# A change to a kernel

A Trainium2 kernel in raw Bass. Each change is traced through the code before it is run; then its result is given, and at the end why.

## The inputs

The reference program's inputs, by name, type and shape:

~~~text
L0_attn_x: float32 [2, 1024, 256]
L0_attn_W_K: float32 [16, 128, 256]
L0_attn_W_Q: float32 [16, 128, 256]
L0_attn_W_V: float32 [16, 128, 256]
L0_attn_W_O: float32 [256, 2048]
L0_ffn_router_weight: float32 [32, 256]
L0_ffn_e_score_correction_bias: float32 [32]
L0_ffn_gate_proj: float32 [32, 128, 256]
L0_ffn_up_proj: float32 [32, 128, 256]
L0_ffn_down_proj: float32 [32, 256, 128]
L0_ffn_shared_gate: float32 [256, 256]
L0_ffn_shared_up: float32 [256, 256]
L0_ffn_shared_down: float32 [256, 256]
~~~

## The kernel

This version passes the check below. Parts that the changes do not touch are left out, as marked.

~~~python
import concourse.bass as bass
import numpy as np
from concourse import mybir
from contextlib import ExitStack
F32 = mybir.dt.float32
F32R = mybir.dt.float32r
BF16 = mybir.dt.bfloat16
ALU = mybir.AluOpType
ACT = mybir.ActivationFunctionType
AX = mybir.AxisListType
P = 128
B, S, D = 2, 1024, 256
H, DH = 16, 128
E, I, SI = 32, 128, 256
G, TOPG, TOPK = 8, 4, 8
SCALE = 2.5
EPS = 1e-5
MASKED = 1.0e30
NEVER = -3.0e38
ND = D // P
NT = S // P
NQ = 512
NC = S // NQ
BC = NQ // P
PAIRS = H // 2
EX = E + SI // I
PAIR = """
# ... lines 28 to 32 left out
START = """
# ... lines 34 to 36 left out
MIDDLE = """
# ... lines 38 to 43 left out
ROUTE = """
# ... lines 45 to 50 left out
LAST = """
# ... lines 52 to 56 left out
def items(order):
    return [(w[0], *(int(i) for i in w[1:].split(".")), *([0] * ("." not in w))) for w in order.split()]
PROJ = [(1, "q", 0), (1, "k", 0), (1, "q", 1), (1, "k", 1),
        (0, "q", 0), (0, "k", 0), (0, "q", 1), (0, "k", 1)] + [(None, "v", n) for n in range(NT // 2)]
NX = len(PROJ)
X_OWN = 4
WARM = 52
ROWS = 2 * NT
TRS = 2 * (BC + NT)
BANKED = TRS + 2 * 2 * NC
NP = B * PAIRS
STATS, APPLY = 2 * BC + 1, BC + 4
TILES = 96
PT = TILES // 2
WORD = 16
BIG = 16384.0
GU = 2 * ND * I
RING, WC = 8, 2 * GU
PRE, WITH_PRE = 6, 5
PRE_LAST = EX - PRE * WITH_PRE
NEWTON = range(NC, B * NC + 2)
NS = B * NT
NTASK = NS + B * PT
LEAD, DEALT_BEHIND = 4, (26, 34, 42, 50)
NSH = SI // I
TAIL = 36
COMBINE = NT + PT + 6
LAST_ROUTED = NT + B * PT - 1
BY_DVE = 5
BY_PE = NT - BY_DVE
ADDS = NT * TOPK + BY_DVE * TOPK
YQ, XQ, GATHERS = 4, 4, 60
SCATTER_FROM, GATHER_FROM = 15, 15 + NT * TOPK // 2
def dealt():
    shared = [("s", 0, i) for i in range(NT)]
    result = shared[:LEAD]
    del shared[:LEAD]
    for u in range(B * PT):
        result.append(("m", *divmod(u, PT)))
        if u in DEALT_BEHIND:
            result.append(shared.pop(0))
    return result + shared + [("s", 1, i) for i in range(NT)]
TASKS = dealt()
def is_rows(g):
    return g < NTASK and TASKS[g][0] == "m"
def routed_at(u):
    return TASKS.index(("m", *divmod(u, PT)))
def step_items(n):
    result = [("A", n + 2, 0)] * (n + 2 < NTASK) + [("E", n + 4, 0)] * is_rows(n + 4)
    return result + [("B", n + 1, 0)] * (n + 1 < NTASK) + [("C", n, 0)]
# ... lines 107 to 120 left out
def tail_items():
    result, late = [], [("F", 1, k * NT + t) for k in range(TOPK) for t in range(BY_DVE)]
    for n in range(TAIL, NTASK):
        if n >= LAST_ROUTED:
            result += late[:BY_DVE]
            del late[:BY_DVE]
        result += step_items(n)
        if n >= COMBINE and 2 * (n - COMBINE) < NT * TOPK:
            result += [("F", 0, 2 * (n - COMBINE)), ("F", 0, 2 * (n - COMBINE) + 1)]
        if n > LAST_ROUTED:
            result += [("D", t, n - LAST_ROUTED - 1) for t in range(BY_DVE, NT)]
    return result + late + [("S", t, 0) for t in range(BY_DVE, NT)]
def woven(order, extra):
    result = list(order)
    for n, item in reversed(list(enumerate(extra))):
        result.insert((n + 1) * len(order) // (len(extra) + 1), item)
    return result
START, PAIR, MIDDLE = items(START), items(PAIR), items(MIDDLE)
ROUTE, LAST = items(ROUTE), items(LAST) + after_attention()
SLOTS = woven(PAIR, [("G", 0, n) for n in range(10)] + [("K", 0, 0), ("Q", 0, 0)])
DISPATCH = woven(PAIR, [("K", 0, n) for n in range(1, 7)] + [("J", 0, 0), ("Z", 0, 0)]
                 + [("K", 0, n) for n in range(7, 19)])
def flat(t):
    return t[:, :, :].rearrange("p a b -> p (a b)")
def walk(order):
    count = {"TW": 0, "V": 0, "XYLMQJZ": 0}
    for kind, k, n in order:
        group = next((g for g in count if kind in g), None)
        yield kind, k, n, count.get(group)
        if group:
            count[group] += 1
def count_of(order, what):
    return next(m for *item, m in walk(order) if tuple(item) == what)
def t_count(k, n):
    return [0, BC, BC + NT, 2 * BC + NT][k] + n
def uses(order):
    return sum(kind in "XYLMQJZ" for kind, _, _ in order)
def runs():
    result, x_before = [], uses(START)
    for first, end, order in [(0, PAIRS - 1, PAIR), (PAIRS - 1, PAIRS, MIDDLE), (PAIRS, PAIRS + 1, ROUTE),
                              (PAIRS + 1, PAIRS + 2, SLOTS), (PAIRS + 2, PAIRS + 3, DISPATCH),
                              (PAIRS + 3, NP - 1, PAIR),
                              (NP - 1, NP, LAST)]:
        result.append((first, end, order, x_before))
        x_before += (end - first) * uses(order)
    return result
RUNS = runs()
X_ROUTE, X_SLOTS, X_DISPATCH, X_LAST = RUNS[2][3], RUNS[3][3], RUNS[4][3], RUNS[-1][3]
def each_pair(engine, pair, unroll_from=NP, loop_to=NP):
    for first, end, order, x_before in RUNS:
        b = first // PAIRS
        if end - first == 1 or first >= unroll_from:
            for p in range(first, end):
                pair(b, p, order, (p - first) * NX + x_before)
        else:
            with engine.Fori(first, min(end, loop_to) if first < loop_to else end) as p:
                pair(b, p, order, (p - first) * NX + x_before)
            for p in range(loop_to, end) if first < loop_to else ():
                pair(b, p, order, (p - first) * NX + x_before)
def pow_count(q):
    return sum(5 if n in NEWTON else 1 for n in range(q))
def apply_count(q):
    return sum(BC if n in NEWTON else APPLY for n in range(q))
def norm_of(order, half):
    return half + B * NC if order in (ROUTE, LAST) else half
def gathered(i):
    return i % NT, i // NT
def scored(k):
    return ((k + 1) // 2) % 2, (k + 1) % 2, k == 3
def width(r):
    return P * (r + 1)
def first_column(r):
    return P if width(r) == NQ + P else 0
def key_cuts(r):
    cut = NQ - first_column(r)
    return [(0, min(cut, max(width(r), 2 * P)))] + [(cut, width(r))] * (width(r) > cut)
def layer(nc, x, w_a, w_b, w_o, router, bias, experts, out):
    with ExitStack() as ctx:
        build(nc, ctx, x, w_a, w_b, w_o, router, bias, experts, out)
def build(nc, ctx, x, w_a, w_b, w_o, router, bias, experts, out):
    def sb(name, shape, dt=F32, until=ctx):
        return until.enter_context(nc.sbuf_tensor(name, shape, dt))
    def sem(name):
        return ctx.enter_context(nc.semaphore("s_" + name))
    ws = nc.dram_tensor("ws", [EX, P, 2 * GU], F32, kind="Internal").ap()
    xs = [nc.dram_tensor(f"xs_{b}", [TILES * P, D], F32, kind="Internal").ap() for b in range(B)]
    acc = sb("acc", [P, B * NT, D])
    xT_hi = sb("xT_hi", [P, ND, B * S], F32R)
# ... lines 209 to 213 left out
    var, inv = sb("var", [P, 2, BC]), sb("inv", [P, 2, BC])
    tmp, tmp2, scale = sb("tmp", [P, 2, BC]), sb("tmp2", [P, 2, BC]), sb("scale", [P, 2, BC])
    raw_a, a_hi, a_lo = sb("raw_a", [P, 1024]), sb("a_hi", [P, 1024], F32R), sb("a_lo", [P, 1024], F32R)
    raw_b = sb("raw_b", [P, 512])
    neg_max = sb("neg_max", [P, NT])
    row_sum, inv_sum = sb("row_sum", [P, NC, BC]), sb("inv_sum", [P, NC, BC])
    rw, bias_bc = sb("router_w", [P, ND, E]), sb("bias_bc", [P, E])
    rw_hi, rw_lo = sb("router_hi", [P, ND, E], F32R), sb("router_lo", [P, ND, E], F32R)
# ... lines 222 to 236 left out
    need = [sb(f"need{b}", [1, TOPK], mybir.dt.int32) for b in range(B)]
    owners = [sb(f"owners{b}", [1, TILES // WORD], mybir.dt.int32) for b in range(B)]
    bit, gain = sb("bit", [1, TILES]), sb("gain", [1, TILES])
    bits = sb("bits", [1, TILES // WORD])
    ends = [sb(f"ends{b}", [1, E], mybir.dt.int32) for b in range(B)]
    called = [sb(f"called{b}", [1, E], mybir.dt.int32) for b in range(B)]
    expT_b1, counts_b1 = raw_a[0:E, :], raw_b[:, 0:(NT + 1) * E]
    with ExitStack() as attention:
        prob = [sb(f"prob{c}", [P, BC, NQ * (c + 1)], F32, attention) for c in range(NC)]
        pT_hi = [sb(f"pT_hi{n}", [P, NQ], F32R, attention) for n in range(3)]
        pT_lo = [sb(f"pT_lo{n}", [P, NQ], F32R, attention) for n in range(3)]
        split_to = [sb(f"split_to{n}", [P, 2 * GU], F32R, attention) for n in range(2)]
        raw = [sb(f"raw{n}", [P, GU], F32, attention) for n in range(2)]
        sb("above_raw", [P, 1312], F32, attention)
        v_hi = [sb(f"v_hi{a}", [P, NT, DH], F32R, attention) for a in range(2)]
        v_lo = [sb(f"v_lo{a}", [P, NT, DH], F32R, attention) for a in range(2)]
        v_raw = sb("v_raw", [P, NT, DH], F32, attention)
        q_hi = [sb(f"q_hi{a}", [P, S], F32R, attention) for a in range(2)]
        q_lo = [sb(f"q_lo{a}", [P, S], F32R, attention) for a in range(2)]
        k_hi = [sb(f"k_hi{a}", [P, S], F32R, attention) for a in range(2)]
        k_lo = [sb(f"k_lo{a}", [P, S], F32R, attention) for a in range(2)]
        b_hi, b_lo = [sb(w, [P, 512], F32R, attention) for w in ("b_hi", "b_lo")]
        raw_o = sb("raw_o", [P, 2, D], F32, attention)
        o_hi = [sb(f"o_hi{a}", [P, D], F32R, attention) for a in range(2)]
        o_lo = [sb(f"o_lo{a}", [P, D], F32R, attention) for a in range(2)]
        pL_hi, pL_lo = [sb(w, [P, 2 * P], F32R, attention) for w in ("pL_hi", "pL_lo")]
        z_hi, z_lo = [sb(w, [P, NQ], F32R, attention) for w in ("z_hi", "z_lo")]
    with ExitStack() as routing:
        sb("below_split", [P, 6 * S + 6 * NQ], F32, routing)
        room_b0 = [sb(f"room{n}", [P, S], F32, routing) for n in range(3)]
        counts_b0 = sb("counts", [P, (NT + 1) * E], F32, routing)
        expT_b0 = sb("expT", [E, S], F32, routing)
    ring_cols = sb("ring", [P, RING * WC], F32R)
    above_ring = sb("above_ring", [P, 4 * D])
    shared_gu = [sb(f"shared_gu{n}", [P, 2 * GU], F32R)[:, :] for n in range(NSH)]
    shared_down = [sb(f"shared_down{n}", [P, D])[:, :] for n in range(NSH)]
    down_cols = sb("ring_down", [P, RING * D])
    ring_down = [down_cols[:, n * D:(n + 1) * D] for n in range(RING)]
# ... lines 275 to 279 left out
    yg += [t[:, d, n * D:(n + 1) * D].bitcast(F32) for t in (xT_hi, xT_lo) for d in range(ND) for n in range(S // D)]
    yg += [t[:, n * D:(n + 1) * D] for t, count in ((later, 4), (above_ring, 4), (raw_a, 4)) for n in range(count)]
    yg += [xn[:, t, :] for t in range(NT)]
    xq = [sb(f"xq{n}", [P, 4, D])[:, :, :] for n in range(XQ)]
# ... lines 284 to 297 left out
    ps_s = [ctx.enter_context(nc.psum_tensor(f"ps_s{n}", [P, S], F32)) for n in range(2)]
    ps_t = [ctx.enter_context(nc.psum_tensor(f"ps_t{n}", [P, NQ], F32)) for n in range(2)]
    ps_z = ctx.enter_context(nc.psum_tensor("ps_z", [P, NQ], F32))
    ps_x = ctx.enter_context(nc.psum_tensor("ps_x", [P, NQ], F32))
# ... lines 302 to 306 left out
    s_const, s_load = sem("const"), [sem(f"load{n}") for n in range(B * NT // 2)]
# ... lines 308 to 310 left out
    s_stats, s_pow, s_apply = sem("stats"), sem("pow"), sem("apply")
    s_a, s_b, s_v1 = sem("split_a"), sem("split_b"), sem("split_v1")
    s_o = [sem(f"split_o{a}") for a in range(2)]
    s_pool = sem("pool_hi")
    s_scores, s_row, s_max, s_exp = sem("scores"), sem("row"), sem("max"), sem("exp")
    s_bank, s_hi, s_bank_free = sem("bank"), sem("pT_hi"), sem("bank_free")
    s_pv = sem("pv")
    s_x, s_x_hi, s_x_free = sem("x"), sem("x_hi"), sem("x_free")
    s_z_hi, s_z_lo = sem("z_hi"), sem("z_lo")
    s_inv = sem("inv_sum")
# ... lines 321 to 325 left out
    s_xq, s_xT, s_xs_hi, s_xs_lo = [sem(f"xq{n}") for n in range(XQ)], sem("xT"), sem("xs_hi"), sem("xs_lo")
    s_gu, s_silu, s_h = sem("gu"), sem("silu"), sem("h")
    s_hT, s_hT_out = sem("hT"), sem("hT_out")
    s_y, s_y_out, s_y_add = sem("y"), sem("y_out"), sem("y_add")
    s_y_shared, s_shared = sem("y_shared"), sem("shared")
    s_ys = [sem(f"ys{n}") for n in range(YQ)]
    s_yg, s_acc = [sem(f"yg{n}") for n in range(GATHERS)], sem("acc")
    s_diagonal, s_sum = sem("diagonal"), sem("sum")
    s_need = sem("need")
    s_out = [sem(f"out{b}") for b in range(B)]
    MAX0, EXP0, BANK0, PV0, X0, O0 = 2, 2, 2, 3, 1, 1
    WS0, YS0 = 16, 16
    CONSTS = 23 + WORD
    X_SCORES = [X0 + x_before + count_of(order, ("M", b, 0)) + 1
                for b, (order, x_before) in enumerate([(ROUTE, X_ROUTE), (LAST, X_LAST)])]
    X_RANKS = [X0 + x_before + count_of(order, ("Q", b, 0)) + 1
               for b, (order, x_before) in enumerate([(SLOTS, X_SLOTS), (LAST, X_LAST)])]
    X_NEED = [X0 + x_before + count_of(order, ("Z", b, 0)) + 1
              for b, (order, x_before) in enumerate([(DISPATCH, X_DISPATCH), (LAST, X_LAST)])]
    X_TOKENS = X0 + X_LAST + count_of(LAST, ("Y", 2 * NC - 1, ND - 1)) + 1
    def done(g):
        what, b, i = TASKS[g]
        return (s_y, 2 * (b * PT + i) + 2) if what == "m" else (s_y_shared, b * NT + i + 1)
    def y_done(b, t):
        return b * TILES + t
    def load_x(engine, n):
        b, t = divmod(2 * n, NT)
        engine.dma_start(acc[:, 2 * n:2 * n + 2, :],
                         x[b, t * P:(t + 2) * P, :].rearrange("(t p) d -> p t d", p=P))\
            .then_inc(s_load[n], 16)
    block = ctx.enter_context(nc.Block())
    @block.sync
    def _(sp):
# ... lines 359 to 362 left out
        for n in range(2):
            sp.dma_start(raw[n][:, 0:GU], experts[n][:, 0:GU]).then_inc(s_raw[n], 16)
            sp.sem_inc(s_ws[n], WS0)
        sp.wait_ge(s_const, CONSTS)
        def store_split(e, p, k, last):
            sp.wait_ge(s_pre, p * PRE + k + 1)
            sp.dma_start(ws[e], split_to[k % 2][:, 0:2 * GU].bitcast(F32)).then_inc(s_ws[k % 2], 16)
            if not last:
                sp.dma_start(raw[k % 2][:, 0:GU], experts[e + 2][:, 0:GU]).then_inc(s_raw[k % 2], 16)
        def pair(p, now, then, count, fill):
            sp.wait_ge(s_a, 2 * (p + 1))
            if then is not None:
# ... lines 375 to 401 left out
        def relay(b, place):
            sp.wait_ge(s_ring[place % RING if b == 0 else (-1 - place) % RING],
                       32 * (place // RING + (1 if b == 0 else E // RING)))
            sp.sem_inc(s_w, 1)
        def load(slot, which, wanted):
            sp.dma_start(ring[slot].bitcast(F32), ws[which], cond=wanted).then_inc(s_ring[slot], 16)
            sp.dma_start(ring_down[slot], experts[which][:, GU:], cond=wanted).then_inc(s_ring[slot], 16)
        def has_tokens(b, e):
            return sp.value_load(called[b][0:1, e:e + 1], min_val=0, max_val=1)
        def until_done(b, e):
            until = sp.value_load(ends[b][0:1, e:e + 1], min_val=0, max_val=TILES)
            sp.wait_ge(s_y, until + y_done(b, 0))
        sp.wait_ge(s_tables, 1)
        for n in range(NSH):
            sp.dma_start(shared_gu[n].bitcast(F32), ws[E + n]).then_inc(s_shared, 16)
            sp.dma_start(shared_down[n], experts[E + n][:, GU:]).then_inc(s_shared, 16)
        sp.wait_ge(s_pv, PV0 + NP * TRS)
        for e in range(E):
            wanted = has_tokens(0, e) if RING <= e < E - RING else None
# ... lines 421 to 446 left out
    def _(pool):
# ... lines 448 to 458 left out
        for signal in s_ys:
            pool.sem_inc(signal, YS0)
        def split(hi, lo, src, count, done):
            pool.tensor_tensor(hi, src, zero[:, 0:1].to_broadcast([P, src.shape[-1]]),
                               ALU.add).then_inc(s_pool, 1)
            pool.wait_ge(s_pool, count + 1)
            pool.tensor_tensor(lo, src, hi.bitcast(F32), ALU.subtract).then_inc(done, 1)
        def power(q):
            pool.wait_ge(s_stats, (q + 1) * STATS)
# ... lines 468 to 479 left out
            pool.wait_ge(s_pow, own + 4)
            pool.tensor_tensor(scale[:, k, :], inv[:, k, :], tmp[:, k, :], ALU.mult).then_inc(s_pow, 1)
        def split_a(count):
            for part in range(2):
                at = slice(part * 512, (part + 1) * 512)
                split(a_hi[:, at], a_lo[:, at], raw_a[:, at], count + part, s_a)
        power(0)
        power(1)
        pool.wait_ge(s_apply, APPLY - BC)
        pool.wait_ge(s_raw_a, 16)
        split_a(0)
        pool.wait_ge(s_raw_b, 16)
        split(b_hi[:, :], b_lo[:, :], raw_b[:, :], 2, s_b)
        pool.wait_ge(s_raw_o[0], 16)
        split(o_hi[0][:, :], o_lo[0][:, :], raw_o[:, 0, :], 3, s_o[0])
        pool.wait_ge(s_in, 32)
        split(flat(rw_hi), flat(rw_lo), flat(rw), 4, s_router)
        pool.memset(pL_hi[:, 0:P].bitcast(F32), 0.0).then_inc(s_const, 1)
        pool.memset(pL_lo[:, 0:P].bitcast(F32), 0.0).then_inc(s_const, 1)
        pool.memset(flat(taken), 0.0).then_inc(s_const, 1)
        pool.memset(ones[:, :], 1.0).then_inc(s_const, 1)
        pool.memset(seen[:, 0, :], 0.0).then_inc(s_const, 1)
        pool.memset(tri[:, :], 1.0).then_inc(s_const, 1)
        pool.memset(below[:, :, :], 1.0).then_inc(s_const, 1)
        pool.memset(earlier[:, :, :], 1.0).then_inc(s_const, 1)
        pool.memset(gain[:, :], 0.0).then_inc(s_const, 1)
        for i in range(WORD):
            pool.memset(bit[:, :].rearrange("p (w i) -> p w i", i=WORD)[:, :, i],
                        float(2 ** (4 + i)) if i else 0.0).then_inc(s_const, 1)
        pool.iota(number_int, pattern=[[1, TILES]], base=0, channel_multiplier=0).then_inc(s_const, 1)
        pool.iota(thr_int, pattern=[[P, NT]], base=0, channel_multiplier=0).then_inc(s_const, 1)
        pool.wait_ge(s_const, 16 + 1 + WORD)
        pool.tensor_copy(number[:, :], number_int).then_inc(s_const, 1)
        pool.tensor_copy(thr[:, 1:], thr_int[:, 1:]).then_inc(s_const, 1)
        pool.memset(thr[:, 0:1], -1.0).then_inc(s_const, 1)
        pool.affine_select(out=tri[:, :], in_=tri[:, :], compare_op=ALU.is_gt, fill=0.0,
                           base=0, pattern=[[1, P]], channel_multiplier=-1).then_inc(s_const, 1)
        pool.affine_select(out=below[:, :, :], in_=below[:, :, :], compare_op=ALU.is_gt, fill=0.0,
                           base=0, pattern=[[1, E], [-1, E]], channel_multiplier=0).then_inc(s_const, 1)
        pool.affine_select(out=earlier[:, :, :], in_=earlier[:, :, :], compare_op=ALU.is_gt, fill=0.0,
                           base=0, pattern=[[1, G], [-1, G]], channel_multiplier=0).then_inc(s_const, 1)
        def split_v1(p, count, x_before):
            pool.wait_ge(s_x_free, x_before + X0)
            pool.wait_ge(s_pv, PV0 + p * TRS)
            split(flat(v_hi[1]), flat(v_lo[1]), flat(v_raw), count, s_v1)
        def split_o1(p, count):
            pool.wait_ge(s_raw_o[1], 16 * p + 16)
            pool.wait_ge(s_bank, p * BANKED + 1)
            split(o_hi[1][:, :], o_lo[1][:, :], raw_o[:, 1, :], count, s_o[1])
        def pre_split(p, k, count):
            pool.wait_ge(s_raw[k % 2], 16 * (PRE // 2 * p + k // 2) + 16)
            pool.wait_ge(s_ws[k % 2], 16 * (PRE // 2 * p + k // 2) + WS0)
            split(split_to[k % 2][:, 0:GU], split_to[k % 2][:, GU:2 * GU], raw[k % 2][:, 0:GU], count, s_pre)
        def scatter(b, i):
            t, k = divmod(i, TOPK)
            pool.indirect_dma_start(
                xs[b], bass.IndirectOffsetOnAxis(ap=slots[b][:, t, k:k + 1], axis=0),
                xn[:, t, :], None).then_inc(s_xs[b], 16)
        def paced_scatters(p, values, done):
            for n, v in enumerate(values):
                pool.wait_ge(s_pv, PV0 + p * TRS + v)
                scatter(0, (p - PAIRS - 3) * 16 + done + n)
        def pair(b, p, order, x_before):
# ... lines 543 to 579 left out
            pool.wait_ge(s_raw_o[0], 16 * p + 32)
            pool.wait_ge(s_pv, PV0 + p * TRS + t_count(2, 0) + 1)
            split(o_hi[0][:, :], o_lo[0][:, :], raw_o[:, 0, :], n + 1, s_o[0])
            n += 2
# ... lines 584 to 591 left out
        def behind_task(g):
            pool.wait_ge(*done(g))
        def gather(b, i):
            t, k = gathered(i)
            n = (b * NT * TOPK + i) % GATHERS
            pool.indirect_dma_start(
                yg[n], None, xs[b],
                bass.IndirectOffsetOnAxis(ap=slots[b][:, t, k:k + 1], axis=0)).then_inc(s_yg[n], 16)
# ... lines 600 to 620 left out
    def _(pe):
        pe.sem_inc(s_pv, PV0)
        pe.wait_ge(s_const, 6)
        for _ in range(WARM):
            pe.transpose(ps_t[0][:, 0:P], ident[:, :], ident[:, :])
        def three(to, w_hi, w_lo, m_hi, m_lo, start, stop, joins=False):
            pe.matmul(to, w_hi, m_hi, start=start, stop=False, skip_group_check=joins)
            pe.matmul(to, w_hi, m_lo, start=False, stop=False, skip_group_check=joins)
            return pe.matmul(to, w_lo, m_hi, start=False, stop=stop, skip_group_check=joins)
        def transpose_xn(q, d, bank):
            for t in range(BC):
                pe.wait_ge(s_apply, apply_count(q + 1) - BC + t + 1)
                last = pe.transpose(bank[:, t * P:(t + 1) * P],
                                    xn[:, q % NC * BC + t, d * P:(d + 1) * P], ident[:, :])
            last.then_inc(s_x, 1)
        def project(b, n, bank, weights):
            a, what, part = PROJ[n]
            if a == 1:
                pe.wait_ge(s_b, weights)
# ... lines 640 to 643 left out
            if what == "v":
                for j in range(2):
                    t = b * S + (2 * part + j) * P
                    for d in range(ND):
                        m = slice(512 + d * 2 * DH, 512 + (d + 1) * 2 * DH)
                        last = three(bank[:, j * 2 * DH:(j + 1) * 2 * DH],
                                     xT_hi[:, d, t:t + P], xT_lo[:, d, t:t + P],
                                     w_hi[:, m], w_lo[:, m], d == 0, d == ND - 1)
            else:
                at = 0 if what == "q" else ND * DH
                t = b * S + part * NQ
                for d in range(ND):
                    w = slice(at + d * DH, at + (d + 1) * DH)
                    last = three(bank[:, :], w_hi[:, w], w_lo[:, w], xT_hi[:, d, t:t + NQ],
                                 xT_lo[:, d, t:t + NQ], d == 0, d == ND - 1)
            last.then_inc(s_x, 1)
        def scores(a, r, row, x_need):
            pe.wait_ge(s_max, row + MAX0 - 1)
            pe.wait_ge(s_x_free, x_need + X0)
            q = slice(r * P, (r + 1) * P)
            for k0, k1 in key_cuts(r):
                to = ps_s[r % 2][:, first_column(r) + k0:first_column(r) + k1]
                last = three(to, q_hi[a][:, q], q_lo[a][:, q], k_hi[a][:, k0:k1],
                             k_lo[a][:, k0:k1], True, True)
            last.then_inc(s_scores, 1)
        def transpose(c, n, bank, use, rows):
            pe.wait_ge(s_bank_free, use + BANK0 - 1)
            pe.wait_ge(s_exp, rows + EXP0)
            for j in range(max(n - c * BC, 0), BC):
                last = pe.transpose(bank[:, j * P:(j + 1) * P], prob[c][:, j, n * P:(n + 1) * P],
                                    ident[:, :])
            last.then_inc(s_bank, 1)
        def times_v(a, c, n, t, t_use):
            pe.wait_ge(s_bank_free, t_use + BANK0 + 1)
            diag = max(n - c * BC, 0)
            if diag == BC - 1:
                m_hi, m_lo, q0 = pL_hi[:, :], pL_lo[:, :], (BC - 2) * P
            else:
                q0 = diag * P
                m_hi, m_lo = pT_hi[t % 3][:, q0:], pT_lo[t % 3][:, q0:]
            three(ps_z[:, q0:], v_hi[a][:, n, :], v_lo[a][:, n, :], m_hi, m_lo, n == 0,
                  n == (c + 1) * BC - 1).then_inc(s_pv, 1)
        def project_out(a, n, bank, use, chunk, weights):
            pe.wait_ge(s_bank_free, use + BANK0 - 1)
            pe.wait_ge(s_z_lo, chunk)
            pe.wait_ge(s_o[a], weights)
            for j in range(2):
                q = slice((2 * n + j) * P, (2 * n + j + 1) * P)
                last = three(bank[:, j * D:(j + 1) * D], z_hi[:, q], z_lo[:, q],
                             o_hi[a][:, :], o_lo[a][:, :], True, True)
            last.then_inc(s_bank, 1)
        def attend(kind, k, n, m, p, order, x_before):
            a, c = k // 2, k % 2
            if kind == "R":
# ... lines 698 to 702 left out
            elif kind == "T":
                transpose(c, n, ps_t[m % 2], p * BANKED + m, p * ROWS + a * NT + (c + 1) * BC)
            elif kind == "V":
                if a == 1 and n == 0:
                    pe.wait_ge(s_v1, p + 1)
                times_v(a, c, n, m, p * BANKED + count_of(order, ("T", k, n)))
            elif kind == "W":
                project_out(a, n, ps_t[m % 2], p * BANKED + m, p * 4 + k + 1,
                            p + 1 if a == 0 else p + 1 + O0)
        def logits(b, c, to):
            at = slice(b * S + c * NQ, b * S + (c + 1) * NQ)
            for d in range(ND):
                last = three(to[0:E, :], rw_hi[:, d, :], rw_lo[:, d, :], xT_hi[:, d, at],
                             xT_lo[:, d, at], d == 0, d == ND - 1)
            last.then_inc(s_x, 1)
        def transpose_scores(to, b):
            for t in range(NT):
                last = pe.transpose(to[:, t * E:(t + 1) * E], expT[b][:, t * P:(t + 1) * P],
                                    ident[0:E, 0:E])
            last.then_inc(s_x, 1)
        def count_ranks(b):
            pe.wait_ge(s_seen, b + 1)
            pe.matmul(ps_x[:, 0:NT * E], ones[:, :], seen[:, 0:NT, :].rearrange("p t e -> p (t e)"),
                      start=True, stop=False)
            pe.matmul(ps_x[:, 0:NT * E], tri[:, :], flat(chosen), start=False, stop=True)
            pe.matmul(ps_x[:, NT * E:(NT + 1) * E], ones[:, :], seen[:, NT, :],
                      start=True, stop=True).then_inc(s_x, 1)
        def turn(to, t, rows):
            pe.transpose(to, t, ident[0:rows, 0:rows]).then_inc(s_x, 1)
        weights, downs, at_tile = {}, {}, {}
        def expert(b, j):
            w, n = divmod(j, WORD)
            if n == 0:
                word = pe.value_load(owners[b][0:1, w:w + 1], min_val=0, max_val=2 ** (WORD + 4) - 1)
                at_tile["word"], at_tile["expert"] = word, pe.snap(word & (E - 1))
            else:
                at_tile["expert"] = pe.snap(at_tile["expert"] + (at_tile["growth"] & 1), min_val=0,
                                            max_val=E - 1)
            at_tile["growth"] = at_tile["word"] >> (5 + n)
            return at_tile["expert"]
# ... lines 743 to 772 left out
        def transpose_rows(g):
            _, b, i = TASKS[g]
            u = b * PT + i
            if u % 2 == 0:
                pe.wait_ge(s_xq[u // 2 % XQ], 16 * (u // 2 // XQ) + 16)
            for j in range(2):
                for d in range(ND):
                    at = (j * ND + d) * P
                    last = pe.transpose(ps_xT[u % 2][:, at:at + P],
                                        xq[u // 2 % XQ][:, u % 2 * 2 + j, d * P:(d + 1) * P], ident[:, :])
            last.then_inc(s_xT, 1)
        def transpose_h(g):
            if g == 0:
                pe.wait_ge(s_bank_free, BANK0 + NP * BANKED)
            else:
                pe.wait_ge(s_hT_out, g)
            pe.wait_ge(s_h, g + 1)
            for j in range(2):
                last = pe.transpose(ps_hT[:, j * I:(j + 1) * I], h[g % 2][:, j * I:(j + 1) * I], ident[:, :])
            last.then_inc(s_hT, 1)
        def down(g):
# ... lines 794 to 796 left out
            if g == 0:
                pe.wait_ge(s_bank_free, BANK0 + NP * BANKED)
            elif g == 1:
                pe.wait_ge(s_z_lo, NP * 4)
# ... lines 801 to 814 left out
        def moe(kind, g):
            if kind == "A":
                gate_up(g)
            elif kind == "B":
                transpose_h(g)
            elif kind == "C":
                down(g)
            elif kind == "E":
                transpose_rows(g)
        for kind, k, n, m in walk(START):
# ... lines 825 to 833 left out
            elif kind == "R":
                scores(0, n, n, count_of(START, ("X", X_OWN + 1, 0)) + 1)
        pe.wait_ge(s_const, CONSTS)
        pe.wait_ge(s_router, 1)
        def pair(b, p, order, x_before):
# ... lines 839 to 864 left out
        def add_gathered(t, k):
            j, i = k * BY_PE + t - BY_DVE, NT * TOPK + k * NT + t
            if j == 0:
                pe.wait_ge(s_xs_lo, B * PT)
            pe.wait_ge(s_diagonal, j + 1)
            pe.wait_ge(s_yg[i % GATHERS], 16 * (i // GATHERS) + 16)
            pe.matmul(ps_sum[t - BY_DVE], diagonal[:, j % 8, :], yg[i % GATHERS], start=k == 0,
                      stop=k == TOPK - 1).then_inc(s_sum, 1)
# ... lines 873 to 878 left out
    def _(act):
# ... lines 880 to 882 left out
        act.dma_start(raw_o[:, 0, :], w_o[0]).then_inc(s_raw_o[0], 16)
        act.sem_inc(s_exp, EXP0)
        def xn_high(half, d, bank, use):
            act.wait_ge(s_x, use + 1)
            act.activation(xT_hi[:, d, half * NQ:(half + 1) * NQ], bank[:, :],
                           ACT.Copy).then_inc(s_x_hi, 1)
        def project(n, bank, use):
            a, what, part = PROJ[n]
            act.wait_ge(s_x, use + 1)
            if what == "v":
                src = bank[:, :].rearrange("p (t a h) -> p a t h", t=2, a=2)
                t = slice(2 * part, 2 * part + 2)
                act.activation(v_raw[:, t, :], src[:, 1], ACT.Copy)
                act.activation(v_hi[0][:, t, :], src[:, 0], ACT.Copy).then_inc(s_x_hi, 1)
            elif what == "q":
                act.activation(q_hi[a][:, part * NQ:(part + 1) * NQ], bank[:, :], ACT.Copy,
                               scale=-DH ** -0.5).then_inc(s_x_hi, 1)
            else:
                act.activation(k_hi[a][:, part * NQ:(part + 1) * NQ], bank[:, :],
                               ACT.Copy).then_inc(s_x_hi, 1)
        def exponentials(r, row):
            act.wait_ge(s_max, row + MAX0 + 1)
            c, j = r // BC, r % BC
            to = prob[c][:, j, 0:width(r)]
            act.activation(to, to, ACT.Exp, scale=-1.0, bias=neg_max[:, r:r + 1],
                           accum_out=row_sum[:, c, j:j + 1]).then_inc(s_exp, 1)
        def attend(kind, k, n, m, p):
            c = k % 2
            if kind == "R":
                na, c_, is_next = scored(k)
                r = c_ * BC + n
                exponentials(r, (p + 1) * ROWS + r if is_next else p * ROWS + na * NT + r)
            elif kind == "T":
                t = t_count(k, n)
                act.wait_ge(s_bank, p * BANKED + m + 1)
                act.wait_ge(s_pv, p * TRS + t + PV0 - 2)
                j = max(n - c * BC, 0)
                to = pL_hi[:, P:] if j == BC - 1 else pT_hi[t % 3][:, j * P:]
                act.activation(to, ps_t[m % 2][:, j * P:], ACT.Copy).then_inc(s_hi, 1)
            elif kind == "V" and n == (c + 1) * BC - 1:
                act.wait_ge(s_pv, p * TRS + m + PV0 + 1)
                act.activation(z_hi[:, :], ps_z[:, :], ACT.Copy).then_inc(s_z_hi, 1)
        def load_rows(q):
            b, i = divmod(q, PT // 2)
            if i == 0:
                act.wait_ge(s_xs[b], 16 * NT * TOPK)
            act.dma_start(xq[q % XQ], xs[b][i * NQ:(i + 1) * NQ, :].rearrange("(t p) d -> p t d", p=P))\
                .then_inc(s_xq[q % XQ], 16)
        def rows_due(u):
            q = u // 2 + XQ
            if u % 2 == 0 or q >= B * PT // 2 or PT // 2 <= q < PT // 2 + XQ - 2:
                return []
            return range(PT // 2, q + 1) if q == PT // 2 + XQ - 2 else [q]
        def store_rows(q):
            b, i = divmod(q, PT // 2)
            act.wait_ge(s_y_out, 2 * q + 2)
            act.dma_start(xs[b][i * NQ:(i + 1) * NQ, :].rearrange("(t p) d -> p t d", p=P),
                          yq[q % YQ].rearrange("p (t d) -> p t d", d=D)).then_inc(s_ys[q % YQ], 16)
        def moe(kind, g):
# ... lines 942 to 951 left out
            elif kind == "B":
                act.wait_ge(s_hT, g + 1)
                if g >= 2:
                    act.wait_ge(*done(g - 2))
                act.activation(hT[g % 2], ps_hT, ACT.Copy).then_inc(s_hT_out, 1)
                if g >= 2 and g - 2 != LAST_ROUTED and is_rows(g - 2) and TASKS[g - 2][2] % 2:
                    store_rows((TASKS[g - 2][1] * PT + TASKS[g - 2][2]) // 2)
            elif kind == "C" and what == "m":
# ... lines 960 to 963 left out
                act.activation(yq[q % YQ][:, u % 2 * NQ:(u % 2 + 1) * NQ], ps_y[g % 2],
                               ACT.Copy).then_inc(s_y_out, 1)
                if g == LAST_ROUTED:
                    store_rows(u // 2)
            elif kind == "E":
                act.wait_ge(s_xT, u + 1)
                act.wait_ge(s_gu, 1 if u < 2 else routed_at(u - 2) + 1)
                act.activation(xs_hi[u % 2], ps_xT[u % 2], ACT.Copy).then_inc(s_xs_hi, 1)
                for q in rows_due(u):
                    load_rows(q)
# ... lines 974 to 981 left out
        def pair(_, p, order, x_before):
            for kind, k, n, m in walk(order):
# ... lines 984 to 987 left out
                elif kind == "L":
                    act.wait_ge(s_x, x_before + m + 1)
                    act.activation(expT[k][:, n * NQ:(n + 1) * NQ], ps_x[0:E, :], ACT.Exp,
                                   scale=-1.0).then_inc(s_x_hi, 1)
                elif kind == "M":
                    act.wait_ge(s_x, x_before + m + 1)
                    act.activation(flat(score), ps_x[:, 0:NT * E], ACT.Copy).then_inc(s_x_hi, 1)
                elif kind == "Q":
                    act.wait_ge(s_x, x_before + m + 1)
                    act.activation(counts[k], ps_x[:, 0:(NT + 1) * E], ACT.Copy).then_inc(s_x_hi, 1)
                elif kind == "J":
                    act.wait_ge(s_x, x_before + m + 1)
                    act.activation(worst_by[k], ps_x[0:NT * TOPK, 0:P], ACT.Copy).then_inc(s_x_hi, 1)
                elif kind == "Z":
                    act.wait_ge(s_x, x_before + m + 1)
                    act.activation(worst_row[k], ps_x[0:1, 0:NT * TOPK], ACT.Copy).then_inc(s_x_hi, 1)
                elif kind in "ABCE":
                    moe(kind, k)
# ... lines 1006 to 1008 left out
        for kind, g, k in tail_items():
            if kind == "D":
# ... lines 1011 to 1013 left out
                act.activation(diagonal[:, j % 8, :], ident[:, :], ACT.Copy,
                               scale=ck[1][:, g, k:k + 1]).then_inc(s_diagonal, 1)
            elif kind not in "FS":
                moe(kind, g)
    @block.vector
    def _(dve):
# ... lines 1020 to 1022 left out
        def norm(q, stage):
# ... lines 1024 to 1038 left out
            if stage == 2:
                own = apply_count(q)
                dve.wait_ge(s_pow, pow_count(q + 1))
                if q not in NEWTON:
# ... lines 1043 to 1050 left out
                    dve.wait_ge(s_apply, own + 3)
                    dve.tensor_tensor(scale[:, k, :], inv[:, k, :], tmp[:, k, :],
                                      ALU.mult).then_inc(s_apply, 1)
                    dve.wait_ge(s_apply, own + 4)
            for t in range(2 * stage - 4, 2 * stage - 2):
                dve.tensor_scalar(xn[:, q % NC * BC + t, :], acc[:, tile + t, :], mv[:, k, t, 0:1],
                                  scale[:, k, t:t + 1], ALU.subtract, ALU.mult).then_inc(s_apply, 1)
        def xn_low(half, d, bank, use):
            at = slice(half * NQ, (half + 1) * NQ)
            dve.wait_ge(s_x_hi, use + 1)
            dve.tensor_tensor(xT_lo[:, d, at], bank[:, :], xT_hi[:, d, at].bitcast(F32),
                              ALU.subtract).then_inc(s_x_free, 1)
        def project(n, bank, use):
            a, what, part = PROJ[n]
            dve.wait_ge(s_x_hi, use + 1)
            if what == "v":
                src = bank[:, :].rearrange("p (t a h) -> p a t h", t=2, a=2)
                t = slice(2 * part, 2 * part + 2)
                dve.tensor_tensor(v_lo[0][:, t, :], src[:, 0], v_hi[0][:, t, :].bitcast(F32),
                                  ALU.subtract).then_inc(s_x_free, 1)
            elif what == "q":
                at = slice(part * NQ, (part + 1) * NQ)
                dve.scalar_tensor_tensor(q_lo[a][:, at], bank[:, :], -DH ** -0.5,
                                         q_hi[a][:, at].bitcast(F32), ALU.mult,
                                         ALU.subtract).then_inc(s_x_free, 1)
            else:
                at = slice(part * NQ, (part + 1) * NQ)
                dve.tensor_tensor(k_lo[a][:, at], bank[:, :], k_hi[a][:, at].bitcast(F32),
                                  ALU.subtract).then_inc(s_x_free, 1)
        def maximum(r, row):
            dve.wait_ge(s_scores, row + 1)
            dve.sem_inc(s_row, 1)
            first = first_column(r)
            dve.tensor_tensor_reduce(prob[r // BC][:, r % BC, 0:width(r)],
                                     ps_s[r % 2][:, first:first + width(r)],
                                     later_keys[:, S - width(r):], 1.0, -NEVER, ALU.add, ALU.min,
                                     neg_max[:, r:r + 1]).then_inc(s_max, 1)
        def attend(kind, k, n, m, b, p):
            a, c = k // 2, k % 2
            if kind == "R":
                na, c_, is_next = scored(k)
                r = c_ * BC + n
                maximum(r, (p + 1) * ROWS + r if is_next else p * ROWS + na * NT + r)
            elif kind == "T":
                t = t_count(k, n)
                j = max(n - c * BC, 0)
                hi = pL_hi[:, P:] if j == BC - 1 else pT_hi[t % 3][:, j * P:]
                lo = pL_lo[:, P:] if j == BC - 1 else pT_lo[t % 3][:, j * P:]
                dve.wait_ge(s_hi, p * TRS + t + 1)
                dve.tensor_tensor(lo, ps_t[m % 2][:, j * P:], hi.bitcast(F32),
                                  ALU.subtract).then_inc(s_bank_free, 1)
                if n == 0:
                    dve.reciprocal(inv_sum[:, c, :], row_sum[:, c, :]).then_inc(s_inv, 1)
            elif kind == "V" and n == (c + 1) * BC - 1:
                dve.wait_ge(s_z_hi, p * 4 + k + 1)
                dve.tensor_tensor(z_lo[:, :], ps_z[:, :], z_hi[:, :].bitcast(F32),
                                  ALU.subtract).then_inc(s_z_lo, 1)
            elif kind == "W":
                dve.wait_ge(s_bank, p * BANKED + m + 1)
                dve.wait_ge(s_inv, p * 4 + k + 1)
                for j in range(2):
                    q = 2 * n + j
                    to = acc[:, b * NT + c * BC + q, :]
                    last = dve.scalar_tensor_tensor(
                        to, ps_t[m % 2][:, j * D:(j + 1) * D], inv_sum[:, c, q:q + 1],
                        to, ALU.mult, ALU.add)
                last.then_inc(s_bank_free, 1)
        routed = 0
        def step(*instructions):
            nonlocal routed
            for instruction in instructions:
                instruction.then_inc(s_route, 1)
            routed += len(instructions)
        def ready():
            dve.wait_ge(s_route, routed)
# ... lines 1126 to 1264 left out
        written = {}
        def last_write(b, t, signal, count):
            if (b, t) in written:
                dve.wait_ge(*written[b, t])
            written[b, t] = signal, count
        def moe(kind, g):
# ... lines 1271 to 1280 left out
            elif kind == "C" and what == "s":
                if g == 0:
                    dve.wait_ge(s_bank_free, BANK0 + NP * BANKED)
                dve.wait_ge(*done(g))
                last_write(b, i, s_y_add, b * NT + i + 1)
# ... lines 1286 to 1291 left out
        def combine(b, i):
            t, k = gathered(i)
            at = b * NT * TOPK + i
            dve.wait_ge(s_yg[at % GATHERS], 16 * (at // GATHERS) + 16)
            last_write(b, t, s_acc, at + 1 if b == 0 else NT * TOPK + k * BY_DVE + t + 1)
            to = acc[:, b * NT + t, :]
            dve.scalar_tensor_tensor(to, yg[at % GATHERS], ck[b][:, t, k:k + 1], to,
                                     ALU.mult, ALU.add).then_inc(s_acc, 1)
# ... lines 1300 to 1310 left out
        dve.wait_ge(s_in, 32)
        dve.wait_ge(s_const, CONSTS)
        def pair(b, p, order, x_before):
            for kind, k, n, m in walk(order):
                if kind == "N":
                    if n == 0 and order is LAST and k >= NC:
                        use = count_of(order, ("W", k, 1)) + 1
                        dve.wait_ge(s_bank_free, BANK0 + p * BANKED + use)
                    if n == 2 and order is LAST and k == NC:
                        dve.wait_ge(s_xs[0], 16 * NT * TOPK)
# ... lines 1321 to 1325 left out
                elif kind == "L":
                    dve.wait_ge(s_x_hi, x_before + m + 1)
                    part = expT[k][:, n * NQ:(n + 1) * NQ]
                    dve.tensor_scalar(part, part, 1.0, None, ALU.add).then_inc(s_x_free, 1)
                elif kind == "M":
                    dve.wait_ge(s_x_hi, x_before + m + 1)
                    dve.reciprocal(flat(score), flat(score)).then_inc(s_x_free, 1)
                elif kind == "G":
                    route(k, n)
                elif kind == "K":
                    dispatch(k, n)
                elif kind == "Q":
                    dve.wait_ge(s_x_hi, x_before + m + 1)
                    dve.tensor_tensor(rooms[k][0][:, 0:E * NT].rearrange("p (e j) -> p e j", j=NT),
                                      counts[k][:, NT * E:].unsqueeze(2).to_broadcast([P, E, NT]),
                                      thr[:, :].unsqueeze(1).to_broadcast([P, E, NT]),
                                      ALU.is_gt).then_inc(s_x_free, 1)
                elif kind == "J":
                    dve.wait_ge(s_x_hi, x_before + m + 1)
                    dve.tensor_reduce(worst[k], worst_by[k], AX.X, ALU.min).then_inc(s_x_free, 1)
                elif kind == "Z":
                    dve.wait_ge(s_x_hi, x_before + m + 1)
                    step(dve.tensor_reduce(worst_of[k], worst_row[k].rearrange("p (t k) -> p k t", k=TOPK),
                                           AX.X, ALU.min))
# ... lines 1350 to 1367 left out
def kernel(**inputs):
    import concourse.bacc as bacc
    from concourse.bass_utils import run_bass_kernel_spmd
    def by_chunk(w):
        w = np.swapaxes(w, -1, -2)
        w = w.reshape(*w.shape[:-2], ND, P, w.shape[-1])
        return np.swapaxes(w, -3, -2)
# ... lines 1375 to 1380 left out
    def shared(w):
        return w.reshape(SI // I, I, D)
# ... lines 1383 to 1398 left out
    args = [nc.dram_tensor(k, v.shape, mybir.dt.from_np(v.dtype), kind="ExternalInput").ap()
            for k, v in arrays.items()]
    out = nc.dram_tensor("out_dram", (B, S, D), F32, kind="ExternalOutput").ap()
# ... lines 1402 to 1405 left out
~~~

## The check

Each version is built for the chip and then run in the instruction-level simulator with its race detector on. The run must end, and the outputs must be finite and agree with the reference within bounds. A version can fail by a data race, a semaphore race, a deadlock, NaN or inf, wrong values, a read of memory that it has not written, or a refusal by the build. The simulator fills memory that was never written with NaN and refuses most reads of bytes that still belong to an earlier tile. The race detector takes semaphore waits and drains, with what follows from them, as order. Queue order serves between TensorE's matmuls and transposes, except in the row-tile case below; on another engine it does not order a compute instruction's write after an earlier compute instruction's read, whatever the distance. It also counts as data races, when nothing orders them, two engines on one PSUM bank and 32-partition quadrant, reads included; two matmuls from different row tiles of one tiling mode into one bank and quadrant; and two Pool instructions in which different Q7 cores both read or both write the same 16 partitions, the cores being counted from each operand's start partition. A wait on an engine's compute instruction covers its earlier compute instructions. Most reads of SBUF or PSUM bytes last written under another tensor's name are refused, padding included.

## Change 1, to the kernel above

~~~diff
--- before.py
+++ after.py
@@ -193,7 +193,7 @@
     return P if width(r) == NQ + P else 0
 def key_cuts(r):
     cut = NQ - first_column(r)
-    return [(0, min(cut, max(width(r), 2 * P)))] + [(cut, width(r))] * (width(r) > cut)
+    return [(0, min(cut, width(r)))] + [(cut, width(r))] * (width(r) > cut)
 def layer(nc, x, w_a, w_b, w_o, router, bias, experts, out):
     with ExitStack() as ctx:
         build(nc, ctx, x, w_a, w_b, w_o, router, bias, experts, out)
@@ -259,7 +259,8 @@
         raw_o = sb("raw_o", [P, 2, D], F32, attention)
         o_hi = [sb(f"o_hi{a}", [P, D], F32R, attention) for a in range(2)]
         o_lo = [sb(f"o_lo{a}", [P, D], F32R, attention) for a in range(2)]
-        pL_hi, pL_lo = [sb(w, [P, 2 * P], F32R, attention) for w in ("pL_hi", "pL_lo")]
+        pL, v_last = sb("pL", [P, P], F32, attention), sb("v_last", [P, 2, DH], F32, attention)
+        q_first, k_first = [sb(w, [P, P], F32, attention) for w in ("q_first", "k_first")]
         z_hi, z_lo = [sb(w, [P, NQ], F32R, attention) for w in ("z_hi", "z_lo")]
     with ExitStack() as routing:
         sb("below_split", [P, 6 * S + 6 * NQ], F32, routing)
@@ -335,7 +336,7 @@
     s_out = [sem(f"out{b}") for b in range(B)]
     MAX0, EXP0, BANK0, PV0, X0, O0 = 2, 2, 2, 3, 1, 1
     WS0, YS0 = 16, 16
-    CONSTS = 23 + WORD
+    CONSTS = 21 + WORD
     X_SCORES = [X0 + x_before + count_of(order, ("M", b, 0)) + 1
                 for b, (order, x_before) in enumerate([(ROUTE, X_ROUTE), (LAST, X_LAST)])]
     X_RANKS = [X0 + x_before + count_of(order, ("Q", b, 0)) + 1
@@ -494,8 +495,6 @@
         split(o_hi[0][:, :], o_lo[0][:, :], raw_o[:, 0, :], 3, s_o[0])
         pool.wait_ge(s_in, 32)
         split(flat(rw_hi), flat(rw_lo), flat(rw), 4, s_router)
-        pool.memset(pL_hi[:, 0:P].bitcast(F32), 0.0).then_inc(s_const, 1)
-        pool.memset(pL_lo[:, 0:P].bitcast(F32), 0.0).then_inc(s_const, 1)
         pool.memset(flat(taken), 0.0).then_inc(s_const, 1)
         pool.memset(ones[:, :], 1.0).then_inc(s_const, 1)
         pool.memset(seen[:, 0, :], 0.0).then_inc(s_const, 1)
@@ -508,7 +507,7 @@
                         float(2 ** (4 + i)) if i else 0.0).then_inc(s_const, 1)
         pool.iota(number_int, pattern=[[1, TILES]], base=0, channel_multiplier=0).then_inc(s_const, 1)
         pool.iota(thr_int, pattern=[[P, NT]], base=0, channel_multiplier=0).then_inc(s_const, 1)
-        pool.wait_ge(s_const, 16 + 1 + WORD)
+        pool.wait_ge(s_const, 14 + 1 + WORD)
         pool.tensor_copy(number[:, :], number_int).then_inc(s_const, 1)
         pool.tensor_copy(thr[:, 1:], thr_int[:, 1:]).then_inc(s_const, 1)
         pool.memset(thr[:, 0:1], -1.0).then_inc(s_const, 1)
@@ -521,7 +520,8 @@
         def split_v1(p, count, x_before):
             pool.wait_ge(s_x_free, x_before + X0)
             pool.wait_ge(s_pv, PV0 + p * TRS)
-            split(flat(v_hi[1]), flat(v_lo[1]), flat(v_raw), count, s_v1)
+            whole = slice(0, (NT - 1) * DH)
+            split(flat(v_hi[1])[:, whole], flat(v_lo[1])[:, whole], flat(v_raw)[:, whole], count, s_v1)
         def split_o1(p, count):
             pool.wait_ge(s_raw_o[1], 16 * p + 16)
             pool.wait_ge(s_bank, p * BANKED + 1)
@@ -661,6 +661,10 @@
             pe.wait_ge(s_max, row + MAX0 - 1)
             pe.wait_ge(s_x_free, x_need + X0)
             q = slice(r * P, (r + 1) * P)
+            if r == 0:
+                pe.matmul(ps_s[0][:, 0:P], q_first[:, :], k_first[:, :], start=True,
+                          stop=True).then_inc(s_scores, 1)
+                return
             for k0, k1 in key_cuts(r):
                 to = ps_s[r % 2][:, first_column(r) + k0:first_column(r) + k1]
                 last = three(to, q_hi[a][:, q], q_lo[a][:, q], k_hi[a][:, k0:k1],
@@ -676,13 +680,13 @@
         def times_v(a, c, n, t, t_use):
             pe.wait_ge(s_bank_free, t_use + BANK0 + 1)
             diag = max(n - c * BC, 0)
+            q0 = diag * P
             if diag == BC - 1:
-                m_hi, m_lo, q0 = pL_hi[:, :], pL_lo[:, :], (BC - 2) * P
+                whole = v_last[:, c, :] if a == 0 else v_raw[:, n, :]
+                pe.matmul(ps_z[:, q0:], whole, pL[:, :], start=False, stop=True).then_inc(s_pv, 1)
             else:
-                q0 = diag * P
-                m_hi, m_lo = pT_hi[t % 3][:, q0:], pT_lo[t % 3][:, q0:]
-            three(ps_z[:, q0:], v_hi[a][:, n, :], v_lo[a][:, n, :], m_hi, m_lo, n == 0,
-                  n == (c + 1) * BC - 1).then_inc(s_pv, 1)
+                three(ps_z[:, q0:], v_hi[a][:, n, :], v_lo[a][:, n, :], pT_hi[t % 3][:, q0:],
+                      pT_lo[t % 3][:, q0:], n == 0, False).then_inc(s_pv, 1)
         def project_out(a, n, bank, use, chunk, weights):
             pe.wait_ge(s_bank_free, use + BANK0 - 1)
             pe.wait_ge(s_z_lo, chunk)
@@ -893,11 +897,19 @@
                 src = bank[:, :].rearrange("p (t a h) -> p a t h", t=2, a=2)
                 t = slice(2 * part, 2 * part + 2)
                 act.activation(v_raw[:, t, :], src[:, 1], ACT.Copy)
-                act.activation(v_hi[0][:, t, :], src[:, 0], ACT.Copy).then_inc(s_x_hi, 1)
+                if part % 2:
+                    act.activation(v_last[:, part // 2, :], src[:, 0, 1], ACT.Copy)
+                split = 2 * part + 2 - (part == NT // 2 - 1)
+                act.activation(v_hi[0][:, 2 * part:split, :], src[:, 0, 0:split - 2 * part],
+                               ACT.Copy).then_inc(s_x_hi, 1)
             elif what == "q":
+                if part == 0:
+                    act.activation(q_first[:, :], bank[:, 0:P], ACT.Copy, scale=-DH ** -0.5)
                 act.activation(q_hi[a][:, part * NQ:(part + 1) * NQ], bank[:, :], ACT.Copy,
                                scale=-DH ** -0.5).then_inc(s_x_hi, 1)
             else:
+                if part == 0:
+                    act.activation(k_first[:, :], bank[:, 0:P], ACT.Copy)
                 act.activation(k_hi[a][:, part * NQ:(part + 1) * NQ], bank[:, :],
                                ACT.Copy).then_inc(s_x_hi, 1)
         def exponentials(r, row):
@@ -917,7 +929,7 @@
                 act.wait_ge(s_bank, p * BANKED + m + 1)
                 act.wait_ge(s_pv, p * TRS + t + PV0 - 2)
                 j = max(n - c * BC, 0)
-                to = pL_hi[:, P:] if j == BC - 1 else pT_hi[t % 3][:, j * P:]
+                to = pL[:, :] if j == BC - 1 else pT_hi[t % 3][:, j * P:]
                 act.activation(to, ps_t[m % 2][:, j * P:], ACT.Copy).then_inc(s_hi, 1)
             elif kind == "V" and n == (c + 1) * BC - 1:
                 act.wait_ge(s_pv, p * TRS + m + PV0 + 1)
@@ -1065,8 +1077,9 @@
             dve.wait_ge(s_x_hi, use + 1)
             if what == "v":
                 src = bank[:, :].rearrange("p (t a h) -> p a t h", t=2, a=2)
-                t = slice(2 * part, 2 * part + 2)
-                dve.tensor_tensor(v_lo[0][:, t, :], src[:, 0], v_hi[0][:, t, :].bitcast(F32),
+                n = 2 - (part == NT // 2 - 1)
+                t = slice(2 * part, 2 * part + n)
+                dve.tensor_tensor(v_lo[0][:, t, :], src[:, 0, 0:n], v_hi[0][:, t, :].bitcast(F32),
                                   ALU.subtract).then_inc(s_x_free, 1)
             elif what == "q":
                 at = slice(part * NQ, (part + 1) * NQ)
@@ -1094,9 +1107,11 @@
             elif kind == "T":
                 t = t_count(k, n)
                 j = max(n - c * BC, 0)
-                hi = pL_hi[:, P:] if j == BC - 1 else pT_hi[t % 3][:, j * P:]
-                lo = pL_lo[:, P:] if j == BC - 1 else pT_lo[t % 3][:, j * P:]
                 dve.wait_ge(s_hi, p * TRS + t + 1)
+                if j == BC - 1:
+                    dve.sem_inc(s_bank_free, 1)
+                    return
+                hi, lo = pT_hi[t % 3][:, j * P:], pT_lo[t % 3][:, j * P:]
                 dve.tensor_tensor(lo, ps_t[m % 2][:, j * P:], hi.bitcast(F32),
                                   ALU.subtract).then_inc(s_bank_free, 1)
                 if n == 0:
~~~

### Trace

1. The hunks, in order.
- `key_cuts`: the first cut of a row block narrows to `width(r)` (PSUM `ps_s`).
- Buffers: `pL_hi`, `pL_lo` go; fp32 `pL` [P,128], `v_last` [P,2,128], `q_first`, `k_first` [P,128] come.
- `CONSTS` 23+16 to 21+16; two Pool memsets go; Pool's own wait 33 to 31.
- `split_v1` splits tiles 0 to 6 of `v_raw` only.
- `scores` for r == 0 becomes one fp32 matmul into `ps_s[0][:, 0:128]`.
- `times_v`, diagonal block: one fp32 matmul from `v_last` or `v_raw` and `pL` into `ps_z[:, 384:512]`.
- ACT `project`: extra copies to `v_last`, `q_first`, `k_first`; `v_hi[0]` tile 7 is not written.
- ACT `attend`: the diagonal copy goes to `pL`.
- DVE `project`: `v_lo[0]` skips tile 7.
- DVE `attend`: for j == 3 the subtract becomes `dve.sem_inc(s_bank_free, 1)`.

2. Cuts. r=1: width 256, first column 0, cut 512, giving (0,256). r=4: width 640, first column 128, cut 384, giving (0,384),(384,640). r=7: width 1024, cut 512, two cuts. r=0 returns earlier; `maximum` reads `ps_s[0][:, 0:128]`, exactly what the new matmul writes. Nothing reads the dropped 128 columns.

3. Constants. The wait at 31: six earlier increments (their lines are left out), seven memsets (`taken`, `ones`, `seen`, `tri`, `below`, `earlier`, `gain`), 16 bits, two iotas: 6+7+16+2 = 31. Six more follow (two copies, one memset, three selects): 37 = 21+16. Agreed.

4. Space. Old pL pair: 2·256·4 = 2048 B. New: 512+1024+512+512 = 2560 B, a growth of 512 B per partition at the top of the attention region. The part before it, with `below_split` and `above_raw`, does not shift. The full total cannot be formed, because several allocations are left out.

5. Accumulation in `ps_z`. c=0: n=0 has q0=0 and start, setting all 512 columns. n=1, 2 add at 128 and 256. n=3 adds columns 384..511, start=False, stop=True. c=1: n=0..4 add all columns, n=7 adds at 384. Does the lost zero-padded half matter? It added zeros to columns 256..383, so it does not. The bank has one group at a time.

6. Who writes the last V tiles. ACT part 1 writes `v_last[:, 0]` from `src[:, 0, 1]`, which is tile 3; part 3 writes `v_last[:, 1]`, tile 7. For part 3, split = 7, so `v_hi[0]` gets tile 6 only, and `v_lo[0]` likewise. Tile 7 is used only with n=7, c=1, diag=3, on the new path. `split_v1` leaves out the same tile. ACT's `v_last` copy precedes the copy that raises `s_x_hi`, DVE waits for that and raises `s_x_free`. No unwritten read appears.

7. `v_raw` for a=1: does the next pair's part 3 overwrite tile 7 before PE reads it in ("V",3,7)? ACT waits on `s_x` from PE's projection, so this is decided by whether the last v projection stands after that V in PE's list. `PAIR` is left out, and this remains open. Previously PE did not read `v_raw`; only Pool's early split did. For tile 3 the needed order is after ("V",2,3). The same kind of question for `q_first`: the a=0 projection of part 0 must follow the a=1 score of row 0; that also depends on the left-out list.

8. `pL` reuse. Diagonals have t = 3, 11, 15, 23, then 27. ACT waits `s_pv` at `p * TRS + t + PV0 - 2`, so V up to t−3 has finished. The nearest earlier reader is t−4. Closed.

9. Bank release. Old DVE code ended each T by a subtract that itself raised `s_bank_free` on completion. Now j == 3 does `dve.wait_ge(s_hi, p * TRS + t + 1)` and `dve.sem_inc(s_bank_free, 1)`. ACT's read of `ps_t` is finished by `s_hi`, so the bank itself is free. The return skips the reciprocal only when n == 0, and n is 3 or 7 here. The total per pair keeps its value.

10. Can that increment overtake the previous subtract's? Take p=0, k=0, with T uses 0..3 and no W before them. T 0.2's subtract raises `s_bank_free` from 4 to 5 when it finishes. T 0.3 on PE waits `use + BANK0 - 1` = 4: uses 0 and 1 freed, so use 2 need not be. ACT's T 0.3 waits `s_bank` and `s_pv` ≥ 3+3−2 = 4, i.e. V 0.0 finished, which needs `s_bank_free` ≥ 3 only. By these waits alone, ACT's `s_hi` for 0.3 can arrive while DVE's subtract of 0.2 is in flight or queued. By them `s_hi` for 0.3 follows ACT's copy of 0.2, not DVE's subtract.

11. The PSUM page of the Trainium skill says sequencer-only semaphore operations wait for earlier instructions to be dispatched, not completed, and that such an increment is no completion signal. So, if nothing in the left-out order ties the two, value 5 can come from use 2's subtract or from use 3's plain increment.

12. Who waits for 5? `times_v` for V 0.2 waits `t_use + BANK0 + 1` = 2+2+1 = 5 and then reads `pT_lo[2]`. Met by the wrong increment, it reads `pT_lo[2]` while DVE writes it. PE's next bank use 4 also waits 4+1 = 5 and could write `ps_t[0]`; that bank's use 2 may still be read by DVE. Does a line on DVE drain between? `maximum` items may stand between, and on DVE they wait on scores, not on DVE's completion; whether ACT's `exponentials`, which wait for them, tie the two is left open. No printed drain or self-wait stands in front of the new increment. The same form returns at t = 11, 15 and 23. The existing `dve.sem_inc(s_row, 1)` is on a semaphore with no completion increments printed, so it does not settle this.

13. Weighing. Arithmetic, shapes, initialisation and constants close. The `v_raw` reuse is undecided, as the list is left out. The printed fault is one semaphore raised both by DVE completions and by an unanchored increment, with waits whose value either can meet; it depends on the sequencer increment being taken as unordered with the running subtract. If the simulator retires it in queue order, the version could pass. The forecast is a semaphore race, with moderate confidence.

Verdict before the run: it fails with a semaphore race (chance of passing: 45 in 100).

### Result

The version failed with a semaphore race.

~~~text
SemaphoreRace: PE (I-4616) waits for semaphore $130 s_bank_free >= 15, which can be met by DVE (I-21821) (incremented it to 15) and also by DVE (I-21825) (incremented it to 16): on hardware the wait may pass after either.
~~~

## Trying a fix

Steps 10 to 12 found this fault. PE's wait for 15 counts use 12's DVE completion (I-21821); I-21825, likely t = 11's `dve.sem_inc(s_bank_free, 1)`, raises 16. A DVE wait for all earlier releases must precede that increment.

~~~diff
--- before.py
+++ after.py
@@ -1110,4 +1110,5 @@
                 dve.wait_ge(s_hi, p * TRS + t + 1)
                 if j == BC - 1:
+                    dve.wait_ge(s_bank_free, p * BANKED + m + BANK0)
                     dve.sem_inc(s_bank_free, 1)
                     return
~~~

Before use m is released, BANK0 plus p * BANKED + m increments exist, all on DVE and earlier in its queue, so the wait can be met and the plain increment follows them. Totals and space stay. A hidden fault remains possible: the left-out `PAIR` decides whether `v_raw` tiles 3 and 7 and `q_first` are rewritten before PE has read them. The cure itself looks firm; that reuse is the main doubt. Chance of passing: 72 in 100.

The patched version passed the check.

The run confirms that the patched version passes, but it was not run on a chip. The patch cures the fault and keeps the change. It gives up queueing DVE's next instructions while an earlier release still runs. "all on DVE" guesses at the left-out line that adds BANK0. "must precede" is too strong: a DVE engine instruction that raises `s_bank_free` on completion would also do. `v_raw` and `q_first` met no race in the simulator.

## Why change 1 failed

The rule is in the PSUM page of the Trainium skill: a sequencer semaphore operation waits only for dispatch of earlier instructions. Before the change, each subtract raised `s_bank_free` on its own completion, and DVE's queue is strict FIFO, so the releases came in order. By that page a chip could be harmed too: PE could read an unfinished `pT_lo` or write a bank still being read (not run).

The trace in hindsight. The forecast was right. Steps 9 to 12 decided it: the bare increment, its missing tie to the running subtract, and the waits on either value. Step 10 rests on a guess at the left-out order, "with T uses 0..3 and no W before them"; the message names 15 and 16, so the pair 5 and 6 is not shown. If V 0.2's wait stands before T 0.3 in PE's list, that first instance is ordered.

The result settles step 13's doubt: the checker does not order the increment behind the subtract. Step 7's doubts on `v_raw` and `q_first` rest on the left-out `PAIR`; the patched version keeps those lines and met no race in the simulator.

To carry over. When a change removes an engine's work but keeps its release as a bare `sem_inc`, check whether earlier instructions on that engine raise the same semaphore on completion, and whether the increment is ordered after those completions, by a wait in front of it for example. An increment ordered after every wait that does not count it is safe too.
